# A change to a kernel

A Trainium2 kernel in raw Bass for eight cores. Each change is traced through the code before it is run; then its result is given, and at the end why.

## The inputs

From the reference program:

~~~python
kernel_name = 'mk_seq_postln_d1_jaxref_1024_abcb57'
def setup_inputs(seed: int = 0):
    np.random.seed(seed)
    _w = jnp.asarray
    def _L0_attn_setup():
        import jax, jax.numpy as jnp
        import numpy as np
        NUM_HEADS = 16
        HIDDEN = 1024
        ATTN_DIM = 64
        HEAD_OUT = 64
        OUT_DIM = 1024
        BATCH, SEQ = (2, 2048)
        def _split_heads(y, h):
            b, s, _ = y.shape
            return y.reshape(b, s, h, -1).transpose(0, 2, 1, 3)
        key = jax.random.key(seed)
        ks = jax.random.split(key, 9)
        s_in = 1.0 / np.sqrt(HIDDEN)
        s_o = 1.0 / np.sqrt(NUM_HEADS * HEAD_OUT)
        return {'x': jax.random.normal(ks[0], (BATCH, SEQ, HIDDEN), dtype=jnp.float32), 'Wq': jax.random.uniform(ks[1], (HIDDEN, NUM_HEADS * ATTN_DIM), jnp.float32, -s_in, s_in), 'bq': jax.random.uniform(ks[2], (NUM_HEADS * ATTN_DIM,), jnp.float32, -s_in, s_in), 'Wk': jax.random.uniform(ks[3], (HIDDEN, NUM_HEADS * ATTN_DIM), jnp.float32, -s_in, s_in), 'bk': jax.random.uniform(ks[4], (NUM_HEADS * ATTN_DIM,), jnp.float32, -s_in, s_in), 'Wv': jax.random.uniform(ks[5], (HIDDEN, NUM_HEADS * HEAD_OUT), jnp.float32, -s_in, s_in), 'bv': jax.random.uniform(ks[6], (HIDDEN, NUM_HEADS * HEAD_OUT)[1:], jnp.float32, -s_in, s_in), 'Wo': jax.random.uniform(ks[7], (NUM_HEADS * HEAD_OUT, OUT_DIM), jnp.float32, -s_o, s_o), 'bo': jax.random.uniform(ks[8], (OUT_DIM,), jnp.float32, -s_o, s_o)}
    _L0_attn_in = _L0_attn_setup()
    def _L0_ffn_setup():
        import jax, jax.numpy as jnp
        import numpy as np
        N_EMBD = 1024
        N_STATE = 4096
        key = jax.random.key(seed)
        k_x, k_w1, k_b1, k_w2, k_b2 = jax.random.split(key, 5)
        x = jax.random.normal(k_x, (4, 2048, N_EMBD), dtype=jnp.float32)
        w1 = jax.random.normal(k_w1, (N_EMBD, N_STATE), dtype=jnp.float32) * (1.0 / np.sqrt(N_EMBD))
        b1 = jax.random.normal(k_b1, (N_STATE,), dtype=jnp.float32) * 0.02
        w2 = jax.random.normal(k_w2, (N_STATE, N_EMBD), dtype=jnp.float32) * (1.0 / np.sqrt(N_STATE))
        b2 = jax.random.normal(k_b2, (N_EMBD,), dtype=jnp.float32) * 0.02
        return {'x': x, 'w1': w1, 'b1': b1, 'w2': w2, 'b2': b2}
    _L0_ffn_in = _L0_ffn_setup()
    _d = {
        "L0_attn_x": _L0_attn_in["x"],
        "L0_attn_Wq": _L0_attn_in["Wq"],
        "L0_attn_bq": _L0_attn_in["bq"],
        "L0_attn_Wk": _L0_attn_in["Wk"],
        "L0_attn_bk": _L0_attn_in["bk"],
        "L0_attn_Wv": _L0_attn_in["Wv"],
        "L0_attn_bv": _L0_attn_in["bv"],
        "L0_attn_Wo": _L0_attn_in["Wo"],
        "L0_attn_bo": _L0_attn_in["bo"],
        "L0_ffn_w1": _L0_ffn_in["w1"],
        "L0_ffn_b1": _L0_ffn_in["b1"],
        "L0_ffn_w2": _L0_ffn_in["w2"],
        "L0_ffn_b2": _L0_ffn_in["b2"],
    }
    _x0 = _d["L0_attn_x"]
    _d["L0_attn_x"] = jax.random.normal(jax.random.fold_in(jax.random.key(seed), 1), (8, 4096, 1024), dtype=_x0.dtype)
    del _x0
    return _d
~~~

## The kernel

This version passes the check below. Parts that the changes do not touch are left out, as marked.

~~~python
import numpy as np
from contextlib import ExitStack
import concourse.bass as bass
import concourse.mybir as mybir
from concourse.bass_utils import run_bass_kernel_spmd
F32 = mybir.dt.float32
BF16 = mybir.dt.bfloat16
AF = mybir.ActivationFunctionType
ALU = mybir.AluOpType
AXX = mybir.AxisListType.X
S = 4096
E = 1024
NP = 8
NQ = 8
NHC = 32
NDS = 16
ND = NQ * NP * NDS
NES = 8
NW = 10
NWB = 96
VW = 32 * 192
LAG = 4
EPS = 1e-5
SCALE = 0.125
U_D, U_T, U_F1, U_F2, U_END = 64, 128, 144, 400, 592
QUOTA = [4] * 36 + [0] + [4] * 48 + [64, 4, 4, 28] + [4] * 39
L_GELU = (85, 88)
START = 4
KG = 7 * 8
NG = 52
G_D, G_T, G_F1, G_F2 = 8, 10, 14, 46
CUM = [sum(QUOTA[:i + 1]) for i in range(len(QUOTA))]
ROWS = {"lo": slice(0, 64), "hi": slice(64, 128), "all": slice(0, 128)}
def due(u):
    return next((i for i, c in enumerate(CUM) if c >= u), len(QUOTA))
def slot(u):
    l = due(u)
    return 5 * l + 1 + min(u - 1 - (CUM[l - 1] if l else 0), 3)
def split(J):
    if J >= ND or J % NDS == 0:
        return False
    if J < 2 * KG - 2:
        return True
    if J < 128 + START:
        return False
    l = (J - START) % 128
    if J < 256 + START and U_D < CUM[l] <= U_T:
        return False
    return QUOTA[l] == 4 and not U_T < CUM[l] <= U_F1
def group(pq, gi):
    return KG + NG * pq + gi - (2 if pq or gi >= G_D else 0)
def f2_place(pq, q4):
    if q4 < 3:
        return pq, U_F2 + 64 * q4, G_F2 + 2 * q4
    if pq < NQ - 1:
        return pq + 1, U_D, G_D
    return pq, U_END, NG
def f2_group(pq, q4, ab):
    b, _, gi = f2_place(pq, q4)
    return group(b, gi + ab)
def rs_index(pq, which, tp):
    if which == 0:
        return 4 * pq + tp - (1 if pq else 0)
    return 4 * pq + 2 if tp == 0 else min(4 * pq + 5, 4 * NQ - 1)
def f2_order():
    seq = [(0, h) for h in range(LAG)]
    for h in range(LAG, NHC, 2):
        seq += [(1, h - LAG), (1, h - LAG + 1), (0, h), (0, h + 1)]
    return seq + [(1, h) for h in range(NHC - LAG, NHC)]
F2_SEQ = f2_order()
F2_ENDS = (F2_SEQ.index((0, NHC - 1)) + 1, 64)
def fill_bank(J, i):
    if J < 2 * KG - 2:
        return (J // 2 + 1) % 2
    l = (J - START) % 128
    u = CUM[l - 1] + i
    if u < U_D:
        return (u // 8) % 2
    if u < U_T:
        return F2_SEQ[u - U_D][0]
    if u < U_F2:
        return (G_F1 + (u - U_F1) // 8) % 2
    return F2_SEQ[(u - U_F2) % 64][0]
def same_bank(J0, J1):
    return bool({fill_bank(J0, 2), fill_bank(J0, 3)} & {fill_bank(J1, 0), fill_bank(J1, 1)})
CHUNKS = ([("x", 0, i) for i in range(2)] + [("q", 0, i) for i in range(4)]
          + [("v", 0, i) for i in range(4)] + [("x", st, i) for st in (1, 2, 3) for i in range(2)]
          + [("k", 0, i) for i in range(4)] + [("x", st, i) for st in (4, 5, 6, 7) for i in range(2)])
ACT_CASTS = {-1: (0, 2), 1: (4,), 3: (6,), 5: (8,), 7: (10,), 9: (12,), 11: (14,), 13: (16,),
             15: (18,), 17: (20,), 19: (22,), 21: (24,), 23: (26,)}
DVE_CASTS = {-1: (1, 3, 5, 7), 1: (9,), 4: (11,), 7: (13,), 9: (15,), 11: (17,), 13: (19,),
             15: (21,), 17: (23,), 19: (25,), 21: (27,)}
NST = 4
def build():
    nc = bass.Bass("TRN2", target_bir_lowering=False)
    def dram_in(name, shape):
        return nc.dram_tensor(name, shape, F32, kind="ExternalInput").ap()
# ... lines 98 to 106 left out
    bo_d = dram_in("bo", [1, E])
    w1_d = dram_in("w1", [NHC * 128, 1024])
    b1_d = dram_in("b1", [128, NHC])
    w2_d = dram_in("w2", [2 * 16 * 128, 1024])
    b2_d = dram_in("b2", [1, E])
    id_d = dram_in("idm", [128, 128])
    y_d = nc.dram_tensor("y", [S, E], F32, kind="ExternalOutput").ap()
    def scratch(name, shape):
        return nc.dram_tensor(name, shape, BF16, kind="Internal").ap()
    q_d = scratch("q_scr", [NQ * 128, S])
    k_d = scratch("k_scr", [NP * 128, S])
    v_d = scratch("v_scr", [NP * 128, VW])
    w1s_d = scratch("w1_scr", [NHC * 128, 1024])
    w2s_d = scratch("w2_scr", [2 * 16 * 128, 1024])
    with ExitStack() as st0:
        def SB(*a):
            return st0.enter_context(nc.sbuf_tensor(*a))
        def PS(*a):
            return st0.enter_context(nc.psum_tensor(*a))
        def sem(name):
            return st0.enter_context(nc.semaphore(name))
        ld_c, ld_id = sem("ld_c"), sem("ld_id")
        ld_st = [sem(f"ld_st{i}") for i in range(NST)]
        act_cast, dve_cast = sem("act_cast"), sem("dve_cast")
# ... lines 131 to 136 left out
        pe_q, act_q = sem("pe_q"), sem("act_q")
        pe_v, dve_v = sem("pe_v"), sem("dve_v")
        pe_kap, dve_kap = sem("pe_kap"), sem("dve_kap")
        pe_k0, dve_k0 = sem("pe_k0"), sem("dve_k0")
        ld_k = [sem("ld_k0"), sem("ld_k1")]
        ld_v = [sem("ld_v0"), sem("ld_v1")]
        ld_q = [sem(f"ld_q{i}") for i in range(NP)]
        pe_s, act_exp = sem("pe_s"), sem("act_exp")
        pe_pv, pe_o, pe_lo = sem("pe_pv"), sem("pe_o"), sem("pe_lo")
        pe_hi = sem("pe_hi")
        dve_raw, dve_dd = sem("dve_raw"), sem("dve_dd")
        dve_rc, dve_norm = sem("dve_rc"), sem("dve_norm")
        pe_fill, dve_fill = sem("pe_fill"), sem("dve_fill")
        ld_h = [sem("ld_h0"), sem("ld_h1")]
        gp_bo, gp_b2 = sem("gp_bo"), sem("gp_b2")
        dve_st, dve_agg, act_ln, act_rs = sem("dve_st"), sem("dve_agg"), sem("act_ln"), sem("act_rs")
        dve_h1b, gp_h1, dve_y = sem("dve_h1b"), sem("gp_h1"), sem("dve_y")
        ld_w = [sem(f"ld_w{i}") for i in range(NW)]
        pe_w2, act_gelu = sem("pe_w2"), sem("act_gelu")
        out_y = [sem("out_y0"), sem("out_y1")]
        eps_pp = SB("eps_pp", [128, 1], F32)
        idb = SB("idb", [128, 128], BF16)
        bq_pp = SB("bq_pp", [128, 8], F32)
        bk_pp = SB("bk_pp", [128, 8], F32)
        kap_pp = SB("kap_pp", [128, 8], F32)
        b1_pp = SB("b1_pp", [128, NHC], F32)
        xpart = SB("xpart", [128, NQ * 8], F32)
        xmean = SB("xmean", [128, 8], F32)
        xmean_b = SB("xmean_b", [128, 8], BF16)
        st_sb = SB("st_sb", [128, 8 * 12], F32)
        mv_sb = SB("mv_sb", [128, 8 * 2], F32)
        lnv_sb = SB("lnv_sb", [128, 8], F32)
        rs_sb = SB("rs_sb", [128, 8], F32)
        bo_bc = SB("bo_bc", [128, E], F32)
        b2_bc = SB("b2_bc", [128, E], F32)
        q_sb = SB("q_sb", [128, NP * 512], BF16)
        with ExitStack() as stA:
            def SBA(*a):
                return stA.enter_context(nc.sbuf_tensor(*a))
# ... lines 176 to 191 left out
        h_sb = [[SB(f"h_sb{i}_{t}", [128, E], F32) for t in range(4)] for i in range(2)]
        h1b_sb = [SB(f"h1b_sb{i}", [128, E], BF16) for i in range(2)]
        h1T_sb = SB("h1T_sb", [128, 8 * 512], BF16)
        hT_sb = SB("hT_sb", [128, NHC * 512], BF16)
        w_sb = w_lo + [SB(f"w_sb{i}", [128, 1024], BF16) for i in range(6, NW)]
        ps_s = [PS("ps_s0", [128, 1024], F32), PS("ps_s1", [128, 1024], F32)]
        ps_od = [PS("ps_od0", [128, 512], F32), PS("ps_od1", [128, 512], F32)]
        pf = [PS("pf0", [128, 512], F32), PS("pf1", [128, 512], F32)]
        qbank = [ps_s[i // 2][:, (i % 2) * 512:(i % 2 + 1) * 512] for i in range(4)]
        vbank = [ps_od[0], ps_od[1], pf[0], pf[1]]
        def block_starts(J):
            if J >= 128 + START and (J - START) % 128 == 0:
                return J // 128 - 1
            return None
        def cast_views(i):
            kind, st, n = CHUNKS[i]
            if kind == "x":
                c0 = st * 4096 + n * 2048
                return xT[:, c0:c0 + 2048], xst[i % NST][:]
            dst = {"q": wq_sb, "k": wk_sb, "v": wv_sb}[kind]
            return (bass.AP(dst, n * 256, [[8 * E, 128], [E, 8], [1, 256]]),
                    bass.AP(xst[i % NST], 0, [[2048, 128], [256, 8], [1, 256]]))
        def wait_chunk(e, kind, st, n):
            i = CHUNKS.index((kind, st, n))
            e.wait_ge((act_cast, dve_cast)[i % 2], i // 2 + 1)
# ... lines 217 to 279 left out
        def pe_part(J, part):
            if split(J):
                return part
            return "all" if part == "lo" else None
        def pe_mm(e, out, lhsT, rhs, part, start, stop):
            r = ROWS[part]
            if part == "all":
                return e.matmul(out, lhsT, rhs, start=start, stop=stop)
            return e.matmul(out, lhsT[r, :], rhs[r, :], start=start and part == "hi",
                            stop=stop and part == "lo", tile_position=(r.start, 0))
        def pe_kproj(e, J, part, i):
# ... lines 291 to 296 left out
            if cc == 0 and n >= 2 and part != "lo":
                e.wait_ge(dve_fill, n - 1)
            m = pe_mm(e, pf[n % 2][:],
                      wk_sb[:, cc * E + p * 128: cc * E + (p + 1) * 128],
                      xT[:, (st * 8 + cc) * 512:(st * 8 + cc + 1) * 512],
                      part, cc == 0, cc == 7)
            if cc == 7 and part != "hi":
                m.then_inc(pe_fill, 1)
        def pe_scores(e, g):
            pair, kc = g // 32, g % 32
            qc, p = pair // NP, pair % NP
            if kc == 0:
# ... lines 309 to 311 left out
                elif p:
                    e.wait_ge(dve_fill, 8 * p)
            for hh in range(2):
                m = e.matmul(ps_s[g % 2][:, hh * 512:(hh + 1) * 512],
# ... lines 316 to 321 left out
        def pe_values(e, j, part, i):
# ... lines 323 to 325 left out
            kc = g % 32
            if part != "hi":
                if j == ND - 1 and i == 0:
                    e.wait_ge(act_exp, 2 * ND)
# ... lines 330 to 339 left out
            else:
                m = e.matmul(ps_od[hh][:], vals, probs, start=(kc == 0 and part == "lo"),
                             stop=(kc == 31 and part == "hi"), tile_position=(r.start, 0))
            if part == "lo" and i % 2:
                m.then_inc(pe_lo, 1)
            elif part == "hi" and i == 1:
                m.then_inc(pe_hi, 1)
            elif part != "lo" and i == 3:
# ... lines 348 to 350 left out
            return m
        def pe_bank(e, n):
            e.wait_ge(dve_fill, n - 1)
        def pe_f2_waits(e, pq, q4, i):
            for ab, hc in F2_SEQ[i:i + 4]:
                n = NWB * pq + NHC + q4 * 16 + hc // 2
                if hc == 0:
                    pe_bank(e, f2_group(pq, q4, ab))
                if ab == 0 and hc % 2 == 0:
                    e.wait_ge(ld_w[n % NW], 16 * (n // NW + 1))
                if q4 == 0 and ab == 0 and hc in (0, 24):
                    e.wait_ge(act_gelu, 2 * pq + 1 + hc // 24)
        def pe_f2(e, pq, q4, which, k):
            b, u0, g0 = f2_place(pq, q4)
            tp = q4 // 2
            for i, (ab, hc) in enumerate(F2_SEQ):
                u = u0 + i + 1
                part = pe_part(128 * (b + 1) + START + due(u), which)
                while k < 5 * due(u):
                    yield
                    k += 1
                if part in ("hi", "all") and i % 4 == 0:
                    pe_f2_waits(e, pq, q4, i)
                while k < slot(u):
                    yield
                    k += 1
                if part is None:
                    continue
                n = NWB * pq + NHC + q4 * 16 + hc // 2
                t0 = hc * 512 + (2 * tp + ab) * 128
                m = pe_mm(e, pf[ab][:], hT_sb[:, t0:t0 + 128],
                          w_sb[n % NW][:, (hc % 2) * 512:(hc % 2 + 1) * 512],
                          part, hc == 0, hc == NHC - 1)
                if part != "hi":
                    if hc == NHC - 1:
                        m.then_inc(pe_fill, 1)
                    elif ab == 1 and hc % 2 == 1:
                        m.then_inc(pe_w2, 1)
            return k
        def pe_post(e, pq, which):
            k = 0
            for tt in range(4):
                for half in range(2):
                    gi = tt * 2 + half
                    for cc in range(8):
                        u = gi * 8 + cc + 1
                        part = pe_part(128 * (pq + 1) + START + due(u), which)
                        while k < 5 * due(u):
                            yield
                            k += 1
                        if part in ("hi", "all") and cc == 0:
                            pe_bank(e, group(pq, gi))
                            if gi == 0:
                                e.wait_ge(ld_wo, 16)
                                e.wait_ge(dve_norm, 2 * NP * (pq + 1))
                        while k < slot(u):
                            yield
                            k += 1
                        if part is None:
                            continue
                        m = pe_mm(e, pf[gi % 2][:],
                                  o_sb[pq % 2][:, cc * 512 + tt * 128: cc * 512 + (tt + 1) * 128],
                                  wo_sb[:, cc * E + half * 512: cc * E + (half + 1) * 512],
                                  part, cc == 0, cc == 7)
                        if part != "hi" and cc == 7:
                            m.then_inc(pe_fill, 1)
            if pq:
                k = yield from pe_f2(e, pq - 1, 3, which, k)
            for tt in range(4):
                gi = G_T + tt
                while k < slot(U_T + 4 * tt + 4):
                    yield
                    k += 1
                if which == "hi":
                    continue
                pe_bank(e, group(pq, gi))
                e.wait_ge(dve_h1b, 4 * pq + tt + 1)
                if pq == 0 and tt == 0:
                    e.wait_ge(ld_id, 16)
                tb = pf[gi % 2][:].bitcast(BF16)
                for cc in range(8):
                    m = e.transpose(tb[:, cc * 128:(cc + 1) * 128],
                                    h1b_sb[tt % 2][:, cc * 128:(cc + 1) * 128], idb[:])
                m.then_inc(pe_fill, 1)
            for hc in range(NHC):
                gi = G_F1 + hc
                n = NWB * pq + hc
                for cc in range(8):
                    u = U_F1 + hc * 8 + cc + 1
                    part = pe_part(128 * (pq + 1) + START + due(u), which)
                    while k < 5 * due(u):
                        yield
                        k += 1
                    if part in ("hi", "all") and cc == 0:
                        pe_bank(e, group(pq, gi))
                        e.wait_ge(ld_w[n % NW], 16 * (n // NW + 1))
                        if hc == 0:
                            e.wait_ge(dve_fill, group(pq, G_F1))
                    while k < slot(u):
                        yield
                        k += 1
                    if part is None:
                        continue
                    m = pe_mm(e, pf[gi % 2][:], w_sb[n % NW][:, cc * 128:(cc + 1) * 128],
                              h1T_sb[:, cc * 512:(cc + 1) * 512], part, cc == 0, cc == 7)
                    if part != "hi" and cc == 7:
                        m.then_inc(pe_fill, 1)
            for q4 in range(3):
                k = yield from pe_f2(e, pq, q4, which, k)
            if pq == NQ - 1:
                yield from pe_f2(e, pq, 3, which, k)
        def pe_program(e):
            pe_stage_a(e)
            first, second = [], []
            n = 0
            for J in range(ND + 1):
                pq = block_starts(J - 1)
                if pq is not None:
                    second.append(pe_post(e, pq, "lo"))
                for post in second:
# ... lines 471 to 474 left out
                for i in range(4):
                    if values and i % 2 == 0:
                        m = pe_values(e, J - 2, "hi", i)
                        late = i == 2 or same_bank(J - 1, J - 1)
                        m.wait_op(pe_lo, 2 * n if late else 2 * n - 1, "sem-ge")
# ... lines 480 to 483 left out
                    if values and i % 2:
                        pe_values(e, J - 2, "hi", i)
                pq = block_starts(J)
                if pq is not None:
                    first.append(pe_post(e, pq, "hi"))
                for post in first:
                    next(post, None)
# ... lines 491 to 493 left out
                for i in range(4):
# ... lines 495 to 501 left out
                    if J < 2 * KG - 2:
                        pe_kproj(e, J, "hi", i)
                    for post in first:
                        next(post, None)
# ... lines 506 to 511 left out
        def act_casts(e, n):
            for i in ACT_CASTS.get(n, ()):
                dst, src = cast_views(i)
                e.wait_ge(ld_st[i % NST], 16 * (i // NST + 1))
                e.activation(dst, src, AF.Copy).then_inc(act_cast, 1)
# ... lines 517 to 529 left out
        def act_exps(e, g):
            if g == 0:
                e.wait_ge(v_out[0], 64)
                e.wait_ge(v_out[1], 64)
            if g >= NES:
                e.wait_ge(pe_pv, (g - NES) // 2 + 1)
            e.activation(es_sb[g % NES][:], ps_s[g % 2][:], AF.Exp, scale=SCALE,
                         ).wait_op(pe_s, g + 1, "sem-ge").then_inc(act_exp, 1)
        def act_rstd(e, pq, which, tp):
            n = rs_index(pq, which, tp)
            c = which * 4 + tp * 2
            e.wait_ge(dve_agg, 2 * (n + 1))
            e.activation(lnv_sb[:, c:c + 2], bass.AP(mv_sb, 2 * c + 1, [[16, 128], [2, 2]]),
                         AF.Ln, bias=eps_pp[:, 0:1]).then_inc(act_ln, 1)
            e.wait_ge(act_ln, n + 1)
            e.activation(rs_sb[:, c:c + 2], lnv_sb[:, c:c + 2], AF.Exp,
                         scale=-0.5).then_inc(act_rs, 1)
        def act_post(e, pq):
            l = 0
            for tp in range(2):
                while l < due(32 * (tp + 1)) + 4:
                    yield
                    l += 1
                act_rstd(e, pq, 0, tp)
            if pq:
                while l < due(U_T) + 4:
                    yield
                    l += 1
                act_rstd(e, pq - 1, 1, 1)
            while l < L_GELU[0]:
                yield
                l += 1
            e.wait_ge(dve_fill, group(pq, G_F1 + 24))
            e.activation(hT_sb[:, 0:24 * 512], hT_sb[:, 0:24 * 512], AF.Gelu).then_inc(act_gelu, 1)
            while l < L_GELU[1]:
                yield
                l += 1
            e.wait_ge(dve_fill, group(pq, G_F1 + 32))
            e.activation(hT_sb[:, 24 * 512:], hT_sb[:, 24 * 512:], AF.Gelu).then_inc(act_gelu, 1)
            while l < due(U_F2 + 128) + 2:
                yield
                l += 1
            act_rstd(e, pq, 1, 0)
            if pq == NQ - 1:
                act_rstd(e, pq, 1, 1)
        def act_program(e):
            act_stage_a(e)
            posts = []
            for J in range(ND + 1):
                if J < ND:
                    act_exps(e, 2 * J)
                pq = block_starts(J - 1)
                if pq is not None:
                    posts.append(act_post(e, pq))
                for post in posts:
# ... lines 585 to 590 left out
        def dve_casts(e, n):
            for i in DVE_CASTS.get(n, ()):
                dst, src = cast_views(i)
                e.wait_ge(ld_st[i % NST], 16 * (i // NST + 1))
                e.tensor_copy(dst, src).then_inc(dve_cast, 1)
        def dve_sums(e, st):
            wait_chunk(e, "x", st, 0)
            wait_chunk(e, "x", st, 1)
            e.reduce_sum(xpart[:, st * 8:(st + 1) * 8],
                         bass.AP(xT, st * 4096, [[NQ * 4096, 128], [512, 8], [1, 512]]),
                         axis=AXX).then_inc(dve_xsum, 1)
            if st == NQ - 1:
                e.wait_ge(dve_xsum, NQ)
                e.reduce_sum(xmean[:], bass.AP(xpart, 0, [[NQ * 8, 128], [1, 8], [8, NQ]]),
                             axis=AXX).then_inc(dve_mean, 1)
                e.wait_ge(dve_mean, 1)
                e.tensor_scalar(xmean_b[:], xmean[:], 1.0 / S, None,
                                ALU.mult).then_inc(dve_mean, 1)
        def dve_stage_a(e):
            e.memset(eps_pp[:], EPS).then_inc(dve_const, 1)
            for i in range(2):
                e.memset(bass.AP(vst[i], 64, [[VW, 128], [192, 32], [1, 64]]), 1.0).then_inc(dve_const, 1)
            dve_casts(e, -1)
            e.wait_ge(ld_c, 16 * 6)
            for st in range(NQ):
                if st >= 2:
                    e.wait_ge(v_out[st % 2], 16 * (st // 2))
                for half in range(2):
                    for j in range(4):
                        n = st * 8 + half * 4 + j
                        e.wait_ge(pe_v, n + 1)
                        e.tensor_tensor(
                            bass.AP(vst[st % 2], half * 4 * 768 + j * 192,
                                    [[VW, 128], [768, 4], [128, 2], [1, 64]]),
                            bass.AP(vbank[n % 4], 0, [[512, 128], [128, 4], [64, 2], [1, 64]]),
                            bass.AP(bv_bc, half * 512, [[E, 128], [128, 4], [64, 2], [1, 64]]),
                            ALU.add).then_inc(dve_v, 1)
                        dve_casts(e, n)
# ... lines 629 to 638 left out
        def dve_kproj(e, n):
            p, st = n // 8 + 1, n % 8
            if p >= 2 and st == 0:
                e.wait_ge(k_out[p % 2], 16 * (p // 2))
            e.wait_ge(pe_fill, n + 1)
            e.tensor_scalar(k_sb[p % 2][:, st * 512:(st + 1) * 512], pf[n % 2][:],
                            bk_pp[:, p:p + 1], kap_pp[:, p:p + 1],
                            ALU.add, ALU.subtract).then_inc(dve_fill, 1)
        def dve_normalize(e, J):
            pair, dj = J // NDS - 1, J % NDS
# ... lines 649 to 666 left out
            if dj == 2:
                if qc >= 2 and p == 0:
                    e.wait_ge(pe_fill, group(qc - 2, 7) + 1)
                e.wait_ge(dve_rc, 2 * (pair + 1))
                for hh in range(2):
                    rows = slice(64 * hh, 64 * hh + 64)
                    e.tensor_tensor(o_sb[qc % 2][rows, p * 512:(p + 1) * 512], raw_sb[hh][rows, :],
                                    dd_sb[rows, :], ALU.mult).then_inc(dve_norm, 1)
        def dve_stats(e, pq, which, tt, half):
            h = h_sb[pq % 2][tt]
            c0 = (which * 4 + tt) * 12 + half * 6
            e.bn_stats(st_sb[:, c0:c0 + 6], h[:, half * 512:(half + 1) * 512]).then_inc(dve_st, 1)
        def dve_mean_var(e, pq, which, tt):
            c = which * 4 + tt
            e.bn_aggr(mv_sb[:, 2 * c:2 * c + 2], st_sb[:, c * 12:(c + 1) * 12]).then_inc(dve_agg, 1)
        def dve_apply(e, pq, which, tt):
            c = which * 4 + tt
            h = h_sb[pq % 2][tt]
            e.wait_ge(act_rs, rs_index(pq, which, tt // 2) + 1)
            if which == 0 and tt >= 2:
                e.wait_ge(pe_fill, group(pq, G_T + tt - 2) + 1)
            dst, signal = (h, dve_y) if which else (h1b_sb[tt % 2], dve_h1b)
            e.tensor_scalar(dst[:], h[:], mv_sb[:, 2 * c:2 * c + 1], rs_sb[:, c:c + 1],
                            ALU.subtract, ALU.mult).then_inc(signal, 1)
        def dve_transposed(e, pq, tt):
            gi = G_T + tt
            e.wait_ge(pe_fill, group(pq, gi) + 1)
            e.tensor_copy(bass.AP(h1T_sb, tt * 128, [[4096, 128], [512, 8], [1, 128]]),
                          pf[gi % 2][:].bitcast(BF16).rearrange("p (c t) -> p c t", c=8),
                          ).then_inc(dve_fill, 1)
        def dve_f2(e, pq, q4, nst, l):
            b, u0, g0 = f2_place(pq, q4)
            half = q4 % 2
            cols = slice(half * 512, (half + 1) * 512)
            for ab in range(2):
                tt = 2 * (q4 // 2) + ab
                h = h_sb[pq % 2][tt]
                n = group(b, g0 + ab)
                while l < due(u0 + F2_ENDS[ab]):
                    yield
                    l += 1
                e.wait_ge(pe_fill, n + 1)
                e.wait_ge(gp_b2, 4 * pq + tt + 1)
                e.tensor_tensor(h[:, cols], pf[ab][:], h[:, cols], ALU.add).then_inc(dve_fill, 1)
                e.wait_ge(dve_fill, n + 1)
                dve_stats(e, pq, 1, tt, half)
                nst += 1
                if half:
                    e.wait_ge(dve_st, nst)
                    dve_mean_var(e, pq, 1, tt)
            return nst, l
        def dve_post(e, pq):
            h = h_sb[pq % 2]
            l = 0
            nst = 16 * pq - (2 if pq else 0)
            for tt in range(4):
                for half in range(2):
                    gi = 2 * tt + half
                    n = group(pq, gi)
                    cols = slice(half * 512, (half + 1) * 512)
                    while l < due(8 * gi + 8):
                        yield
                        l += 1
                    e.wait_ge(pe_fill, n + 1)
                    e.wait_ge(gp_bo, 4 * pq + tt + 1)
                    e.tensor_tensor(h[tt][:, cols], pf[gi % 2][:], h[tt][:, cols],
                                    ALU.add).then_inc(dve_fill, 1)
                    e.wait_ge(dve_fill, n + 1)
                    dve_stats(e, pq, 0, tt, half)
                nst += 2
                e.wait_ge(dve_st, nst)
                dve_mean_var(e, pq, 0, tt)
            for tt in range(2):
                while l < due(U_D) + 2 + tt:
                    yield
                    l += 1
                dve_apply(e, pq, 0, tt)
            if pq:
                nst, l = yield from dve_f2(e, pq - 1, 3, nst, l)
            for tt in range(4):
                while l < due(U_T + 4 * tt + 4):
                    yield
                    l += 1
                dve_transposed(e, pq, tt)
                if tt < 2:
                    dve_apply(e, pq, 0, tt + 2)
            for hc in range(NHC):
                n = group(pq, G_F1 + hc)
                while l < due(U_F1 + 8 * hc + 8):
                    yield
                    l += 1
                e.wait_ge(pe_fill, n + 1)
                e.tensor_scalar(hT_sb[:, hc * 512:(hc + 1) * 512], pf[hc % 2][:],
                                b1_pp[:, hc:hc + 1], None, ALU.add).then_inc(dve_fill, 1)
                if pq and hc in (1, 2):
                    dve_apply(e, pq - 1, 1, hc + 1)
            nst, l = yield from dve_f2(e, pq, 0, nst, l)
            nst, l = yield from dve_f2(e, pq, 1, nst, l)
            for tt in range(2):
                while l < due(U_F2 + 128) + 3 + tt:
                    yield
                    l += 1
                dve_apply(e, pq, 1, tt)
            nst, l = yield from dve_f2(e, pq, 2, nst, l)
            if pq == NQ - 1:
                yield from dve_f2(e, pq, 3, nst, l)
                for tt in (2, 3):
                    dve_apply(e, pq, 1, tt)
        def dve_program(e):
            dve_stage_a(e)
            posts = []
            for J in range(ND + 3):
# ... lines 779 to 781 left out
                pq = block_starts(J - 1)
                if pq is not None:
                    posts.append(dve_post(e, pq))
                for post in posts:
# ... lines 786 to 789 left out
        def sp_stage_a(e):
            for i, (kind, st, n) in enumerate(CHUNKS):
# ... lines 792 to 796 left out
                else:
                    w = {"q": wq_d, "k": wk_d, "v": wv_d}[kind]
                    src = bass.AP(w.tensor, n * 256, [[E, 128], [128 * E, 8], [1, 256]])
                    dst = bass.AP(xst[i % NST], 0, [[2048, 128], [256, 8], [1, 256]])
                e.dma_start(dst, src).then_inc(ld_st[i % NST], 16)
                if i == 3:
                    sp_constants(e)
        def sp_constants(e):
            for src, dst in ((bq_d, bq_pp), (bk_d, bk_pp), (b1_d, b1_pp)):
                e.dma_start(dst[:], src).then_inc(ld_c, 16)
            for src, dst in ((bv_d, bv_bc), (bo_d, bo_bc), (b2_d, b2_bc)):
                e.dma_start(dst[:], bass.AP(src.tensor, 0, [[0, 128], [1, E]])).then_inc(ld_c, 16)
        def sp_load_v(e, pair):
            b = pair % 2
            if pair == 0:
                e.wait_ge(v_out[0], 64)
                e.wait_ge(v_out[1], 64)
                e.wait_ge(q_out[0], 16 * 3)
            if pair == 1:
                e.wait_ge(q_out[1], 16 * 4)
            p = pair % NP
            e.dma_start(v_sb[b][:], v_d[p * 128:(p + 1) * 128, :]).then_inc(ld_v[b], 16)
        def sp_attention(e, J):
            pair = J // NDS
            qc, p = pair // NP, pair % NP
            if J % NDS == 0:
                if pair:
                    e.wait_ge(pe_pv, NDS * pair)
                if qc == 0:
                    if p:
                        e.wait_ge(dve_fill, 8 * p)
                    else:
                        e.wait_ge(dve_k0, 8)
# ... lines 830 to 833 left out
                    if pair + 1 >= NP:
                        e.wait_ge(k_out[p1 % 2], 16 * (p1 // 2 + 1))
                        e.dma_start(k_sb[p1 % 2][:], k_d[p1 * 128:(p1 + 1) * 128, :]).then_inc(ld_k[p1 % 2], 16)
                if 1 <= pair and (pair - 1) // NP + 1 < NQ:
                    qn, p0 = (pair - 1) // NP + 1, (pair - 1) % NP
                    e.dma_start(q_sb[:, p0 * 512:(p0 + 1) * 512],
                                q_d[qn * 128:(qn + 1) * 128, p0 * 512:(p0 + 1) * 512],
                                ).then_inc(ld_q[p0], 16)
            if J % 128 == 113:
                if qc == 0:
                    e.wait_ge(pe_fill, KG)
                if qc >= 2:
                    e.wait_ge(out_y[qc % 2], 64 * (qc // 2))
                for tt in range(4):
                    t0 = qc * 512 + tt * 128
                    e.dma_start(h_sb[qc % 2][tt][:], x_d[t0:t0 + 128, :]).then_inc(ld_h[qc % 2], 16)
        def sp_post(e, pq):
            l = 0
            places = [(pq, 0, due(U_F2 + 128) + 4), (pq, 1, due(U_F2 + 128) + 5)]
            if pq:
                places = [(pq - 1, 2, due(U_F1 + 16) + 4), (pq - 1, 3, due(U_F1 + 24) + 4)] + places
            if pq == NQ - 1:
                places += [(pq, 2, 128), (pq, 3, 128)]
            for b, tt, place in places:
                while l < place:
                    yield
                    l += 1
                e.wait_ge(dve_y, 4 * b + tt + 1)
                t0 = b * 512 + tt * 128
                e.dma_start(y_d[t0:t0 + 128, :], h_sb[b % 2][tt][:]).then_inc(out_y[b % 2], 16)
        def sp_program(e):
            sp_stage_a(e)
            sp_load_v(e, 0)
            posts = []
            for J in range(ND + 1):
                if J < ND:
                    sp_attention(e, J)
                pq = block_starts(J - 1)
                if pq is not None:
                    posts.append(sp_post(e, pq))
                for post in posts:
# ... lines 875 to 880 left out
        def gp_store_q(e, st):
            e.wait_ge(act_q, 8 * (st + 1))
            e.dma_start(q_d[st * 128:(st + 1) * 128, :], qst[st % 2][:]).then_inc(q_out[st % 2], 16)
        def gp_stage_a(e):
            e.dma_start(idb[:], id_d).then_inc(ld_id, 16)
            for st in range(NQ):
                if 1 <= st < NQ - 1:
                    gp_store_q(e, st)
                e.wait_ge(dve_v, 8 * (st + 1))
                e.dma_start(
                    bass.AP(v_d.tensor, st * 768, [[VW, 128], [128 * VW, NP], [1, 768]]),
                    bass.AP(vst[st % 2], 0, [[VW, 128], [768, NP], [1, 768]]),
                ).then_inc(v_out[st % 2], 16)
            gp_store_q(e, NQ - 1)
            e.wait_ge(pe_q, 64)
            e.dma_start(bass.AP(wo_sb, 0, [[8 * E, 128], [E, 8], [1, E]]),
                        bass.AP(wo_d.tensor, 0, [[E, 128], [128 * E, 8], [1, E]]),
                        ).then_inc(ld_wo, 16)
        def gp_cast(e, i):
            src, dst, signal = (w1_d, w1s_d, cast_w1) if i < 16 else (w2_d, w2s_d, cast_w2)
            r0 = (i % 16) * 256
            e.dma_start(dst[r0:r0 + 256, :], src[r0:r0 + 256, :]).then_inc(signal, 16)
        def gp_load_w(e, n):
            if n >= NW:
                pq, c = (n - NW) // NWB, (n - NW) % NWB
                q4, i = (c - NHC) // 16, (c - NHC) % 16
                if c < NHC:
                    e.wait_ge(pe_fill, group(pq, G_F1 + c) + 1)
                elif i == 15:
                    e.wait_ge(pe_fill, f2_group(pq, q4, 1) + 1)
                else:
                    e.wait_ge(pe_w2, 15 * (4 * pq + q4) + i + 1)
            c = n % NWB
            if c < NHC:
                src = w1s_d[c * 128:(c + 1) * 128, :]
            else:
                row = (((c - NHC) // 16) % 2) * 16 + (c - NHC) % 16
                src = w2s_d[row * 128:(row + 1) * 128, :]
            e.dma_start(w_sb[n % NW][:], src).then_inc(ld_w[n % NW], 16)
        def load_due(n):
            if n < NW:
                return 0
            pq, c = (n - NW) // NWB, (n - NW) % NWB
            if c < NHC:
                return due(U_F1 + 8 * c + 8)
            q4, i = (c - NHC) // 16, (c - NHC) % 16
            return due(f2_place(pq, q4)[1] + F2_SEQ.index((1, 2 * i + 1)) + 1)
        def gp_add_bo(e, pq, tt):
            e.wait_ge(ld_h[pq % 2], 64 * (pq // 2 + 1))
            h = h_sb[pq % 2][tt]
            e.tensor_tensor(h[:], h[:], bo_bc[:], ALU.add).then_inc(gp_bo, 1)
        def gp_residual(e, pq, tt):
            h = h_sb[pq % 2][tt]
            n = 4 * pq + tt + 1
            e.wait_ge(dve_h1b, n)
            e.tensor_scalar(h[:], h[:], mv_sb[:, 2 * tt:2 * tt + 1], rs_sb[:, tt:tt + 1],
                            ALU.subtract, ALU.mult).then_inc(gp_h1, 1)
            e.wait_ge(gp_h1, n)
            e.tensor_tensor(h[:], h[:], b2_bc[:], ALU.add).then_inc(gp_b2, 1)
        def gp_post(e, pq):
            n = NWB * pq - 16 + NW if pq else 0
            end = NWB * (pq + 1) - (0 if pq == NQ - 1 else 16 - NW)
            for l in range(len(QUOTA)):
                while n < end and load_due(n) <= l:
                    gp_load_w(e, n)
                    n += 1
                for tt in range(4):
                    if l == (19, 22, 36, 39)[tt]:
                        gp_residual(e, pq, tt)
                yield
            while n < end:
                gp_load_w(e, n)
                n += 1
        def gp_program(e):
            gp_stage_a(e)
            e.wait_ge(ld_c, 16 * 6)
            posts = []
            for J in range(ND + 1):
                if J < 96 and J % 3 == 0:
                    gp_cast(e, J // 3)
                    e.wait_ge(pe_pv, J + 1)
                if J == 120:
                    e.wait_ge(cast_w1, 16 * 16)
                    e.wait_ge(cast_w2, 16 * 16)
                if J < ND and 121 <= J % 128 <= 124:
                    gp_add_bo(e, J // 128, J % 128 - 121)
                pq = block_starts(J - 1)
                if pq is not None:
                    posts.append(gp_post(e, pq))
                for post in posts:
# ... lines 971 to 976 left out
            def _(eng):
                pe_program(eng)
            @block.scalar
            def _(eng):
                act_program(eng)
            @block.vector
            def _(eng):
                dve_program(eng)
            @block.sync
            def _(eng):
                sp_program(eng)
            @block.gpsimd
            def _(eng):
                gp_program(eng)
    return nc
_ID = np.eye(128, dtype=np.float32)
def kernel(L0_attn_x, L0_attn_Wq, L0_attn_bq, L0_attn_Wk, L0_attn_bk,
# ... lines 994 to 999 left out
    xt = lambda a: f(a.reshape(NQ, 512, 8, 128).transpose(0, 3, 2, 1).reshape(NQ * 128, 4096))
    w1 = f(f(L0_ffn_w1).reshape(8, 128, NHC, 128).transpose(2, 1, 0, 3).reshape(NHC * 128, 1024))
    w2 = f(f(L0_ffn_w2).reshape(16, 2, 128, 2, 512).transpose(3, 0, 2, 1, 4).reshape(32 * 128, 1024))
    nc = build()
# ... lines 1004 to 1014 left out
~~~

## The check

Each version is built for the chip and then run in the instruction-level simulator with its race detector on. The run must end, and the outputs must be finite and agree with the reference within bounds. A version can fail by a data race, a semaphore race, a deadlock, NaN or inf, wrong values, a read of memory that it has not written, or a refusal by the build. The simulator fills memory that was never written with NaN and refuses most reads of bytes that still belong to an earlier tile. The race detector takes semaphore waits and drains, with what follows from them, as order. Queue order serves between TensorE's matmuls and transposes, except in the row-tile case below; on another engine it does not order a compute instruction's write after an earlier compute instruction's read, whatever the distance. It also counts as data races, when nothing orders them, two engines on one PSUM bank and 32-partition quadrant, reads included; two matmuls from different row tiles of one tiling mode into one bank and quadrant; and two Pool instructions in which different Q7 cores both read or both write the same 16 partitions, the cores being counted from each operand's start partition. A wait on an engine's compute instruction covers its earlier compute instructions. Most reads of SBUF or PSUM bytes last written under another tensor's name are refused, padding included.

## Change 1, to the kernel above

~~~diff
--- before.py
+++ after.py
@@ -22,13 +22,13 @@
 LAG = 4
 EPS = 1e-5
 SCALE = 0.125
-U_D, U_T, U_F1, U_F2, U_END = 64, 128, 144, 400, 592
-QUOTA = [4] * 36 + [0] + [4] * 48 + [64, 4, 4, 28] + [4] * 39
+U_D, U_F1, U_F2, U_END = 64, 128, 384, 576
+QUOTA = [4] * 32 + [0] * 3 + [4] * 50 + [56, 4, 4, 28] + [4] * 39
 L_GELU = (85, 88)
 START = 4
 KG = 7 * 8
-NG = 52
-G_D, G_T, G_F1, G_F2 = 8, 10, 14, 46
+NG = 48
+G_D, G_F1, G_F2 = 8, 10, 42
 CUM = [sum(QUOTA[:i + 1]) for i in range(len(QUOTA))]
 ROWS = {"lo": slice(0, 64), "hi": slice(64, 128), "all": slice(0, 128)}
 def due(u):
@@ -44,9 +44,9 @@
     if J < 128 + START:
         return False
     l = (J - START) % 128
-    if J < 256 + START and U_D < CUM[l] <= U_T:
+    if J < 256 + START and U_D < CUM[l] <= U_F1:
         return False
-    return QUOTA[l] == 4 and not U_T < CUM[l] <= U_F1
+    return QUOTA[l] == 4
 def group(pq, gi):
     return KG + NG * pq + gi - (2 if pq or gi >= G_D else 0)
 def f2_place(pq, q4):
@@ -76,7 +76,7 @@
     u = CUM[l - 1] + i
     if u < U_D:
         return (u // 8) % 2
-    if u < U_T:
+    if u < U_F1:
         return F2_SEQ[u - U_D][0]
     if u < U_F2:
         return (G_F1 + (u - U_F1) // 8) % 2
@@ -152,6 +152,7 @@
         dve_st, dve_agg, act_ln, act_rs = sem("dve_st"), sem("dve_agg"), sem("act_ln"), sem("act_rs")
         dve_h1b, gp_h1, dve_y = sem("dve_h1b"), sem("gp_h1"), sem("dve_y")
         ld_w = [sem(f"ld_w{i}") for i in range(NW)]
+        ld_t = sem("ld_t")
         pe_w2, act_gelu = sem("pe_w2"), sem("act_gelu")
         out_y = [sem("out_y0"), sem("out_y1")]
         eps_pp = SB("eps_pp", [128, 1], F32)
@@ -416,22 +417,6 @@
                             m.then_inc(pe_fill, 1)
             if pq:
                 k = yield from pe_f2(e, pq - 1, 3, which, k)
-            for tt in range(4):
-                gi = G_T + tt
-                while k < slot(U_T + 4 * tt + 4):
-                    yield
-                    k += 1
-                if which == "hi":
-                    continue
-                pe_bank(e, group(pq, gi))
-                e.wait_ge(dve_h1b, 4 * pq + tt + 1)
-                if pq == 0 and tt == 0:
-                    e.wait_ge(ld_id, 16)
-                tb = pf[gi % 2][:].bitcast(BF16)
-                for cc in range(8):
-                    m = e.transpose(tb[:, cc * 128:(cc + 1) * 128],
-                                    h1b_sb[tt % 2][:, cc * 128:(cc + 1) * 128], idb[:])
-                m.then_inc(pe_fill, 1)
             for hc in range(NHC):
                 gi = G_F1 + hc
                 n = NWB * pq + hc
@@ -445,7 +430,7 @@
                         pe_bank(e, group(pq, gi))
                         e.wait_ge(ld_w[n % NW], 16 * (n // NW + 1))
                         if hc == 0:
-                            e.wait_ge(dve_fill, group(pq, G_F1))
+                            e.wait_ge(ld_t, 64 * (pq + 1))
                     while k < slot(u):
                         yield
                         k += 1
@@ -552,7 +537,7 @@
                     l += 1
                 act_rstd(e, pq, 0, tp)
             if pq:
-                while l < due(U_T) + 4:
+                while l < due(U_F1) + 4:
                     yield
                     l += 1
                 act_rstd(e, pq - 1, 1, 1)
@@ -684,16 +669,10 @@
             h = h_sb[pq % 2][tt]
             e.wait_ge(act_rs, rs_index(pq, which, tt // 2) + 1)
             if which == 0 and tt >= 2:
-                e.wait_ge(pe_fill, group(pq, G_T + tt - 2) + 1)
+                e.wait_ge(ld_t, 64 * pq + 16 * (tt - 1))
             dst, signal = (h, dve_y) if which else (h1b_sb[tt % 2], dve_h1b)
             e.tensor_scalar(dst[:], h[:], mv_sb[:, 2 * c:2 * c + 1], rs_sb[:, c:c + 1],
                             ALU.subtract, ALU.mult).then_inc(signal, 1)
-        def dve_transposed(e, pq, tt):
-            gi = G_T + tt
-            e.wait_ge(pe_fill, group(pq, gi) + 1)
-            e.tensor_copy(bass.AP(h1T_sb, tt * 128, [[4096, 128], [512, 8], [1, 128]]),
-                          pf[gi % 2][:].bitcast(BF16).rearrange("p (c t) -> p c t", c=8),
-                          ).then_inc(dve_fill, 1)
         def dve_f2(e, pq, q4, nst, l):
             b, u0, g0 = f2_place(pq, q4)
             half = q4 % 2
@@ -736,20 +715,13 @@
                 nst += 2
                 e.wait_ge(dve_st, nst)
                 dve_mean_var(e, pq, 0, tt)
-            for tt in range(2):
-                while l < due(U_D) + 2 + tt:
+            for tt in range(4):
+                while l < due(U_D) + (2, 3, 10, 13)[tt]:
                     yield
                     l += 1
                 dve_apply(e, pq, 0, tt)
             if pq:
                 nst, l = yield from dve_f2(e, pq - 1, 3, nst, l)
-            for tt in range(4):
-                while l < due(U_T + 4 * tt + 4):
-                    yield
-                    l += 1
-                dve_transposed(e, pq, tt)
-                if tt < 2:
-                    dve_apply(e, pq, 0, tt + 2)
             for hc in range(NHC):
                 n = group(pq, G_F1 + hc)
                 while l < due(U_F1 + 8 * hc + 8):
@@ -849,6 +821,15 @@
                     e.dma_start(h_sb[qc % 2][tt][:], x_d[t0:t0 + 128, :]).then_inc(ld_h[qc % 2], 16)
         def sp_post(e, pq):
             l = 0
+            for tt in range(4):
+                while l < due(U_D) + (3, 4, 11, 14)[tt]:
+                    yield
+                    l += 1
+                e.wait_ge(dve_h1b, 4 * pq + tt + 1)
+                if pq and tt == 0:
+                    e.wait_ge(pe_fill, group(pq - 1, G_F1 + NHC - 1) + 1)
+                e.dma_start_transpose(bass.AP(h1T_sb, tt * 128, [[4096, 128], [512, 8], [1, 128]]),
+                                      h1b_sb[tt % 2][:]).then_inc(ld_t, 16)
             places = [(pq, 0, due(U_F2 + 128) + 4), (pq, 1, due(U_F2 + 128) + 5)]
             if pq:
                 places = [(pq - 1, 2, due(U_F1 + 16) + 4), (pq - 1, 3, due(U_F1 + 24) + 4)] + places
@@ -945,7 +926,7 @@
                     gp_load_w(e, n)
                     n += 1
                 for tt in range(4):
-                    if l == (19, 22, 36, 39)[tt]:
+                    if l == (19, 22, 31, 36)[tt]:
                         gp_residual(e, pq, tt)
                 yield
             while n < end:
~~~

### Trace

1. The diff, hunk by hunk.
- Constants: `U_T`, `G_T` go. `U_F1` 128, `U_F2` 384, `U_END` 576; `NG` 48; `G_F1` 10, `G_F2` 42; new `QUOTA`.
- `split` and `fill_bank`: the transpose range is dropped.
- New semaphore `ld_t`.
- `pe_post`: the TensorE transposes into `pf` are removed, with their waits on `dve_h1b`, `ld_id` and the bank. F1 now waits `ld_t` at `64 * (pq + 1)`.
- `act_post`: threshold `due(U_F1) + 4`.
- `dve_apply`: for `tt >= 2` the `pe_fill` wait becomes `ld_t >= 64 * pq + 16 * (tt - 1)`. `dve_transposed` is removed.
- `dve_post`: all four applies run before the D group.
- `sp_post`: four DMA transposes from `h1b_sb` to `h1T_sb`, each raising `ld_t` by 16.
- `gp_post`: residuals 2 and 3 move to l = 31 and 36.

2. Does the schedule still add up? The length is 32+3+50+4+39 = 128. The sum is 128+0+200+92+156 = 576 = `U_END`. `CUM[31]` = 128, `CUM[34]` = 128, `CUM[35]` = 132, `CUM[84]` = 328, `CUM[85]` = 384, `CUM[88]` = 420. So F1 unit 129 falls at l = 35 and F1 ends at l = 85, where the GELU thresholds sit. F1 column 23 ends at unit 320, l = 82, before the first GELU. F2 index 44, `(0, 24)`, is unit 429 at l = 91, after the second. The counts agree.

3. Group numbers and banks. Per block there are 8 + 2 + 32 + 6 = 48 groups. For pq = 0: gi 0..7 are 56..63, F1 gi 10..41 are 64..95, F2 gi 42..47 are 96..101. pq = 1 starts at 56+48-2 = 102. The last block's q4 = 3 takes `group(7, 48)` and `group(7, 49)`, contiguous again. `G_F1` and `G_F2` are even, so `pf[gi % 2]` on TensorE equals `pf[hc % 2]` and `pf[ab]` on VectorE. `e.wait_ge(dve_fill, n - 1)` still covers group n-2 on the same bank.

4. Could the row-tile split now put two row tiles on one bank? Layers 32..34 have quota 0, so `QUOTA[l] == 4` keeps them unsplit. For J < 260, D layers stay unsplit through `U_D < CUM[l] <= U_F1`. `fill_bank` gives `F2_SEQ[u - 64]` up to u = 127 and `(10 + (u-128)//8) % 2` after, which match the units issued. The lines of `pe_program` that apply the low-half waits are partly left out; no new mismatch shows in the printed ones.

5. Legality of the new DMA. It is issued from SP, one of the two engines (SP / ACT) from which the Trainium skill's DMA page allows a plain transpose; the dtype is bf16, the destination SBUF, 128 partitions, offsets `tt * 256` bytes. The destination steps partitions in dim 0 only. `[128, 1024]` becomes 8 blocks of `[128, 128]`, placed at stride 512, which is the `cc * 512` layout F1 reads. Whether the builder takes a 3-D destination in that shape is not shown. All transposes share SP, so no second transposing stream exists.

6. Does the first transpose overwrite `h1T_sb` while it is read? For pq >= 1 SP waits `pe_fill` at `group(pq - 1, G_F1 + NHC - 1) + 1`, the last F1 group of the previous block; later transposes follow that wait on SP. For pq = 0 `dve_h1b` at 1 follows VectorE's waits on groups 56 and up, past the stage-A matmuls. SP itself has waited `v_out` and `q_out` (48 for stores 2, 4, 6; 64 for 1, 3, 5, 7). Closed.

7. Does F1 read a finished `h1T_sb`? It waits for 64(pq+1), the full sum of every transpose issued so far, so no other mixture can reach it. That also protects `h1b_sb` at the next block's tt = 0 and 1: VectorE will have waited on F1 groups that TensorE started after that wait.

8. Is there a cycle? VectorE applies at l = 17, 18, 25, 28; SP transposes at 18, 19, 26, 29. VectorE's l = 25 needs SP's l = 18; SP's l = 26 needs VectorE's l = 25. TensorE needs all four at l = 35. The D group on VectorE comes at `due(124)` = 30, after apply 3. GpSimd's l = 31 load needs D's end, and its residual 2 needs the l = 25 apply. ScalarE's rstd 0 and 1 come before VectorE's applies in the counters. No cycle is visible; the tail lines of the programs are left out.

9. Now the partial waits on `ld_t`. SP issues T0 after `e.wait_ge(dve_h1b, 4 * pq + tt + 1)` at 1, T1 at 2. VectorE's applies 0 and 1 carry no `ld_t` wait. So for pq = 0 both T0 and T1 may be in flight before VectorE reaches apply 2. Apply 2 then waits `ld_t >= 16` and overwrites `h1b_sb[0]`, which T0 reads. Question: does 16 mean that T0 finished?

10. The increments come from two DMAs with no order between their completions. SP does not wait for `ld_t` between T0 and T1. The Trainium skill's DMA page says completion is not FIFO per issuing engine, and that with two DMAs in flight on one semaphore a threshold can be met by the later one's engine increments. So a mix such as 8 + 8 satisfies the wait while T0 still reads. Could a VectorE line order T1 after T0? Apply 1 waits only `act_rs`, so no.

11. Apply 3 repeats it: it waits `ld_t >= 32` and overwrites `h1b_sb[1]`. T2 can be issued once apply 2 has signalled, and mixtures can reach 32 while T1 runs. In a middle block, pq = 4, the thresholds are 272 and 288 from a settled base of 256; in pq = 7 they are 464 and 480 from 448. The fault is in every block.

12. Is this the habit of the rest? `ld_w[n % NW]`, `ld_q[p]` and `ld_st[i % NST]` give one semaphore per slot, with the slot's next load held behind its consumer. `ld_c`, `ld_h` and `cast_w1` are waited at full totals. The partial thresholds on `ld_t`, with several transposes open, are new.

13. Remaining places. `gp_residual` writes `h` after `dve_h1b`, so after the apply's read; `gp_b2` still guards `dve_f2`. `idb` is loaded and no longer used, which is harmless. `rs_index` order on ScalarE is unchanged: for pq = 1, indices 3, 4, then 5.

14. Weighing. The arithmetic, banks and total waits hold. The certain structural fault is a wait at 16 and 32 that different transposes' increments can meet. The associated overwrite of `h1b_sb` is its consequence, possible as a data-race report. A builder refusal of the transpose's shape is a lesser possibility. The forecast is a semaphore race on `ld_t` at VectorE's third apply in the first block.

Verdict before the run: it fails with a semaphore race (chance of passing: 14 in 100).

### Result

The version failed with a semaphore race.

~~~text
SemaphoreRace: DVE (I-28218) waits for semaphore $173 ld_t >= 16, which can be met by SP (I-30541) (incremented it to 16) and also by SP (I-30543) (incremented it to 32): on hardware the wait may pass after either.
~~~

## Trying a fix

Steps 9 and 10 found it: the message's `ld_t >= 16` is VectorE's third apply, and the SP increments to 16 and 32 are the first two transposes. Each `h1b_sb` slot needs its own semaphore, which also mends the 32 threshold of step 11.

~~~diff
--- before.py
+++ after.py
@@ -153,5 +153,5 @@
         dve_h1b, gp_h1, dve_y = sem("dve_h1b"), sem("gp_h1"), sem("dve_y")
         ld_w = [sem(f"ld_w{i}") for i in range(NW)]
-        ld_t = sem("ld_t")
+        ld_t = [sem("ld_t0"), sem("ld_t1")]
         pe_w2, act_gelu = sem("pe_w2"), sem("act_gelu")
         out_y = [sem("out_y0"), sem("out_y1")]
@@ -431,5 +431,6 @@
                         e.wait_ge(ld_w[n % NW], 16 * (n // NW + 1))
                         if hc == 0:
-                            e.wait_ge(ld_t, 64 * (pq + 1))
+                            e.wait_ge(ld_t[0], 32 * (pq + 1))
+                            e.wait_ge(ld_t[1], 32 * (pq + 1))
                     while k < slot(u):
                         yield
@@ -670,5 +671,5 @@
             e.wait_ge(act_rs, rs_index(pq, which, tt // 2) + 1)
             if which == 0 and tt >= 2:
-                e.wait_ge(ld_t, 64 * pq + 16 * (tt - 1))
+                e.wait_ge(ld_t[tt % 2], 32 * pq + 16)
             dst, signal = (h, dve_y) if which else (h1b_sb[tt % 2], dve_h1b)
             e.tensor_scalar(dst[:], h[:], mv_sb[:, 2 * c:2 * c + 1], rs_sb[:, c:c + 1],
@@ -830,5 +831,5 @@
                     e.wait_ge(pe_fill, group(pq - 1, G_F1 + NHC - 1) + 1)
                 e.dma_start_transpose(bass.AP(h1T_sb, tt * 128, [[4096, 128], [512, 8], [1, 128]]),
-                                      h1b_sb[tt % 2][:]).then_inc(ld_t, 16)
+                                      h1b_sb[tt % 2][:]).then_inc(ld_t[tt % 2], 16)
             places = [(pq, 0, due(U_F2 + 128) + 4), (pq, 1, due(U_F2 + 128) + 5)]
             if pq:
~~~

Each semaphore gains 32 per block. The second transpose on a slot follows `dve_h1b` of the apply that waited for the first, and the next block's first follows F1, which waits for both totals. So each threshold has one source. The new counts add one semaphore and one TensorE wait, with no new cycle. What remains is whatever the race hid, chiefly the block layout that `dma_start_transpose` writes; a pass is likelier than not. Chance of passing: 77 in 100.

The patched version passed the check.

The pass confirms the cause, the counts and, in the simulator, the layout that `dma_start_transpose` writes; the patched version was not run on a chip. It cures the fault and keeps the transposes of the two slots free to overlap. It gives up one semaphore and adds one TensorE wait per block.

## Why change 1 failed

The deciding rule is in the DMA page of the Trainium skill: completion is not FIFO per issuing engine, and two DMAs in flight on one semaphore can fill each other's count. Before the change, TensorE made the transposes in order and signalled `pe_fill`, so a partial count there named one of them. A chip is exposed too: VectorE could overwrite `h1b_sb[0]` while the first transpose still reads it (not run).

The trace in hindsight. The forecast before the run was right, and steps 9 and 10, which decided it, hold. Step 2 names one entry wrongly: index 44 of `F2_SEQ`, unit 429, is `(1, 20)`, and `(0, 24)` is index 46, unit 431. Both fall at l = 91, and `pe_f2_waits` makes the waits of indices 44 to 47 together at 44, so the step's conclusion stands. In step 8 rstd 1, at l = 19, comes before only the applies that use it, at 25 and 28. Step 11's wait at 32 has the same form, but the message names only 16. Step 5's doubt over the 3-D destination is settled for the builder and the simulator by the patched version, which keeps that call. Steps 4 and 8 rested partly on left-out lines; the pass bears out the conclusions of both in the simulator.

To carry over. When DMAs replace compute steps and share one semaphore, list which can be open at each wait: with more than one open, a threshold below the total of all that may be issued before the wait passes identifies no particular DMA, unless each DMA left out of it is issued only after the full count of the earlier ones has been waited for. Give each reused buffer slot its own semaphore, or hold the later DMA until the earlier one's full count has been waited for.
